# A change to a kernel

A Trainium2 kernel in Tile for eight cores. Each change is traced through the code before it is run; then its result is given, and at the end why.

## The inputs

From the reference program:

~~~python
kernel_name = 'mk_cond_seq_d1_seqx_r2_4a9d24'
~~~

The reference program's inputs, by name, type and shape, before any split over the cores:

~~~text
x: bfloat16 [2, 2048, 512]
cond_1024: bfloat16 [2, 512]
L0_cond_w_scale: bfloat16 [512, 512]
L0_cond_w_offset: bfloat16 [512, 512]
L0_cond_wq: bfloat16 [512, 512]
L0_cond_wk: bfloat16 [512, 512]
L0_cond_wv: bfloat16 [512, 512]
L0_cond_wo: bfloat16 [512, 512]
L0_cond_mlp_ln_scale: bfloat16 [512]
L0_cond_w1: bfloat16 [512, 2048]
L0_cond_w2: bfloat16 [2048, 512]
~~~

## The kernel

This version passes the check below. Parts that the changes do not touch are left out, as marked.

~~~python
import numpy as np
from concourse import mybir
import concourse.bass as bass
AF = mybir.ActivationFunctionType
OP = mybir.AluOpType
AX = mybir.AxisListType
f32 = mybir.dt.float32
bf16 = mybir.dt.bfloat16
f16 = mybir.dt.float16
L, D, NH, KD, MLP = 2048, 512, 16, 32, 2048
NT = L // 128
NCH = 4
SC = float(1.0 / np.sqrt(512.0))
SHIFT = 70.0
# ... lines 15 to 21 stand in the diff
def _rope_tables():
    inv = (10000.0 ** (-np.arange(0, KD, 2, dtype=np.float32) / KD)).astype(np.float32)
    ang = np.arange(L, dtype=np.float32)[:, None] * inv[None, :]
    c, s = np.cos(ang), np.sin(ang)
    cos = np.tile(np.repeat(c, 2, axis=1).T, (4, 1))
    sin = np.tile(np.stack([-s, s], axis=2).reshape(L, KD).T, (4, 1))
    tab = np.stack([cos, sin], axis=1).astype(np.float16)
    return np.ascontiguousarray(tab.reshape(128, 2, NCH, 512).transpose(2, 0, 1, 3))
def _exact_path(tc, ins, out, rope_dram, ident_dram, mask_dram):
    nc = tc.nc
    x, cond = ins["x"], ins["cond_1024"]
    wv3 = lambda nm: ins[nm][:, :].rearrange("(k p) c -> p k c", p=128)
    with (
        tc.sbuf_pool(name="xc", bufs=1) as cp,
        tc.sbuf_pool(name="xw", bufs=2) as wp,
        tc.psum_pool(name="xp", bufs=1) as pp,
    ):
        ident = cp.tile([128, 128], f16, name="xident")
        nc.sync.dma_start(ident[:], ident_dram[:, :])
        identb = cp.tile([128, 128], bf16, name="xidentb")
        nc.vector.tensor_copy(identb[:], ident[:])
        mask = cp.tile([128, 4], f32, name="xmask")
        nc.sync.dma_start(mask[:], mask_dram[:, :])
        nhalf = cp.tile([128, 1], f32, name="xnhalf")
        nc.vector.memset(nhalf[:], -0.5)
        lnw = cp.tile([128, 4], bf16, name="xlnw")
        nc.sync.dma_start(lnw[:], ins["L0_cond_mlp_ln_scale"][:].rearrange("(k p) -> p k", p=128))
        hT = cp.tile([128, 4, L], f16, name="xhT")
        qk = [cp.tile([128, 4, L], f16, name=f"xqk{m}") for m in range(2)]
        Vx = cp.tile([128, NT, 512], bf16, name="xV")
        qm = cp.tile([128, L], f16, name="xqm")
        yall = hT[:].rearrange("p k l -> p (k l)").rearrange("p (t c) -> p t c", c=512)
        def stats(xin):
            st = wp.tile([128, 6], f32, name="xst", tag="xst")
            nc.vector.bn_stats(st[:], xin)
            mv = wp.tile([128, 2], f32, name="xmv", tag="xmv")
            nc.vector.bn_aggr(mv[:], st[:])
            ve = wp.tile([128, 1], f32, name="xve", tag="xve")
            nc.vector.tensor_scalar(ve[:], mv[:, 1:2], EPS, None, OP.add)
            rs = wp.tile([128, 1], f32, name="xrs", tag="xrs")
            nc.gpsimd.tensor_tensor(rs[:], ve[:], nhalf[:], OP.pow)
            return mv, rs
        def transposed(src, idt, dt, dst):
            tp = pp.tile([128, 4, 128], dt, name="xtp", tag="xb", bufs=2)
            for k in range(4):
                nc.tensor.transpose(tp[:, k, :], src[:, 128 * k:128 * k + 128], idt[:])
            nc.vector.tensor_copy(dst, tp[:])
        with tc.For_i(0, 2) as bb:
            xb = x[bass.ds(bb, 1), :, :].rearrange("o l d -> (o l) d")
            condT = wp.tile([128, 4], bf16, name="xcond", tag="xcond")
            nc.sync.dma_start(condT[:], cond[bass.ds(bb, 1), :].rearrange("o (k p) -> p (o k)", p=128))
            mods = []
            for nm in ("L0_cond_w_scale", "L0_cond_w_offset"):
                w = wp.tile([128, 4, 512], bf16, name="xwm", tag="xwm")
                nc.sync.dma_start(w[:], wv3(nm))
                ps = pp.tile([128, 512], f32, name="xps", tag="xa", bufs=2)
                cb_ = wp.tile([128, 4, 128], bf16, name="xcb", tag="xcb")
                nc.vector.tensor_copy(cb_[:], condT[:].unsqueeze(2).to_broadcast([128, 4, 128]))
                for k in range(4):
                    nc.tensor.matmul(ps[:], cb_[:, k, :], w[:, k, :], start=(k == 0), stop=(k == 3))
                md = wp.tile([128, 512], f32, name="xmd", tag=f"xmd{len(mods)}", bufs=1)
                nc.vector.tensor_copy(md[:], ps[:])
                mods.append(md)
            with tc.For_i(0, NT) as t:
                xt = wp.tile([128, 512], bf16, name="xxt", tag="xxt")
                nc.sync.dma_start(xt[:], xb[bass.ds(t * 128, 128), :])
                mv, rs = stats(xt[:])
                h = wp.tile([128, 512], f32, name="xh", tag="xh")
                nc.vector.tensor_scalar(h[:], xt[:], mv[:, 0:1], rs[:], OP.subtract, OP.mult)
                nc.vector.tensor_tensor(h[:], h[:], mods[0][:], OP.mult)
                h16 = wp.tile([128, 512], f16, name="xh16", tag="xh16")
                nc.vector.tensor_tensor(h16[:], h[:], mods[1][:], OP.add)
                transposed(h16, ident, f16, hT[:, :, bass.ds(t * 128, 128)])
            for m, nm in enumerate(("L0_cond_wq", "L0_cond_wk")):
                w = wp.tile([128, 4, 512], bf16, name="xwm", tag="xwm")
                nc.sync.dma_start(w[:], wv3(nm))
                wB = wp.tile([128, 4, 512], bf16, name="xwB", tag="xwB", bufs=1)
                for hh in range(2):
                    nc.vector.tensor_copy(wB[:].rearrange("p k (i h) -> p k i h", h=2)[:, :, :, hh],
                                          w[:].rearrange("p k (i h) -> p k i h", h=2)[:, :, :, 1 - hh])
                with tc.For_i(0, NCH) as j:
                    rp = wp.tile([128, 2, 512], f16, name="xrp", tag="xrp")
                    nc.sync.dma_start(rp[:], rope_dram[bass.ds(j, 1), :, :, :].rearrange("o p a f -> (o p) a f"))
                    for cb in range(4):
                        ts = []
                        for i, ww in enumerate((w, wB)):
                            ps = pp.tile([128, 512], f32, name="xps", tag="xa", bufs=2)
# ... lines 109 to 112 left out
                            ts.append(tt)
                        nc.vector.tensor_tensor(qk[m][:, cb, bass.ds(j * 512, 512)], ts[0][:], ts[1][:], OP.add)
            w = wp.tile([128, 4, 512], bf16, name="xwm", tag="xwm")
            nc.sync.dma_start(w[:], wv3("L0_cond_wv"))
            with tc.For_i(0, NT) as t:
                ps = pp.tile([128, 512], f32, name="xps", tag="xa", bufs=2)
# ... lines 119 to 121 left out
            with tc.For_i(0, 4) as cb:
                with tc.For_i(0, 4) as hh:
# ... lines 124 to 126 left out
                    with tc.For_i(0, NT) as qt:
                        S = pp.tile([128, L], f32, name="xS", tag="xS", bufs=1)
                        for j in range(4):
                            nc.tensor.matmul(S[:, 512 * j:512 * j + 512], qm[:, bass.ds(qt * 128, 128)],
                                             qk[1][:, bass.ds(cb, 1), 512 * j:512 * j + 512].rearrange("p o l -> p (o l)"), start=True, stop=True)
                        mx = wp.tile([128, 1], f32, name="xmx", tag="xmx")
                        nc.vector.reduce_max(mx[:], S[:], axis=AX.X)
                        nm_ = wp.tile([128, 1], f32, name="xnm", tag="xnm")
                        nc.vector.tensor_scalar(nm_[:], mx[:], -SC, None, OP.mult)
                        P = wp.tile([128, L], bf16, name="xP", tag="xP")
                        sm = wp.tile([128, 1], f32, name="xsm", tag="xsm")
                        nc.scalar.activation(P[:], S[:], AF.Exp, bias=nm_[:], scale=SC, accum_out=sm[:])
                        PT = wp.tile([128, 16, 128], bf16, name="xPT", tag="xPT")
                        for q4 in range(4):
                            transposed(P[:, 512 * q4:512 * q4 + 512], identb, bf16, PT[:, 4 * q4:4 * q4 + 4, :])
                        yp = pp.tile([128, 512], f32, name="xps", tag="xa", bufs=2)
                        for kt in range(NT):
                            nc.tensor.matmul(yp[:, 0:32], PT[:, kt, :], Vx[:, kt, bass.ds(cb * 128 + hh * 32, 32)], start=(kt == 0), stop=(kt == NT - 1))
                        rc = wp.tile([128, 1], f32, name="xrc", tag="xrc")
                        nc.vector.reciprocal(rc[:], sm[:])
                        nc.vector.tensor_scalar(yall[:, bass.ds(qt, 1), bass.ds(cb * 128 + hh * 32, 32)].rearrange("p o c -> p (o c)"),
# ... lines 148 to 154 left out
            with tc.For_i(0, NT) as t:
# ... lines 156 to 159 left out
                ps = pp.tile([128, 512], f32, name="xps", tag="xa", bufs=2)
# ... lines 161 to 163 left out
                nc.vector.tensor_tensor(x1[:], ps[:], xt[:], OP.add)
# ... lines 165 to 170 left out
                H = pp.tile([128, L], f32, name="xS", tag="xS", bufs=1)
# ... lines 172 to 176 left out
                ps = pp.tile([128, 512], f32, name="xps", tag="xa", bufs=2)
# ... lines 178 to 180 left out
                nc.vector.tensor_tensor(ot[:], ps[:], x1[:], OP.add)
# ... lines 182 to 198 left out
def _fast_path(tc, ins, out, rope_dram, ident_dram, pid, b, g, bad):
    nc = tc.nc
    x, cond = ins["x"], ins["cond_1024"]
    with (
        tc.sbuf_pool(name="const", bufs=1) as cp,
        tc.sbuf_pool(name="work", bufs=2) as wp,
        tc.psum_pool(name="psum", bufs=1) as pp,
    ):
# ... lines 207 to 212 left out
        WA = cp.tile([128, 4, 2, 128], f16, name="WA")
        WB = cp.tile([128, 4, 2, 128], f16, name="WB")
# ... lines 215 to 218 left out
        xT = [xT0[:, :, 0, :, :], xT1[:, :, 0, :, :], xT23[:, :, 0, :, :], xT23[:, :, 1, :, :]]
        rope = [cp.tile([128, 2, 512], f16, name=f"rope{j}") for j in range(4)]
        qT = [cp.tile([128, 2, 512], f16, name=f"qT{j}") for j in range(4)]
        kT = [cp.tile([128, 2, 512], f16, name=f"kT{j}") for j in range(4)]
        V = [cp.tile([128, 4, 4, 33], bf16, name=f"V{j}") for j in range(4)]
# ... lines 224 to 230 left out
        nhalf = cp.tile([128, 4], f32, name="nhalf")
        sane = cp.tile([128, 8], f32, name="sane")
        ones = cp.tile([128, 1], f16, name="ones")
        mpad = [cp.tile([128, 2, 4, 128], f16, name=f"mpad{j}") for j in range(2)]
        mx = cp.tile([128, NCH, 2, 4, 2], f32, name="mx")
        xo = x[:, :, :].rearrange("b (c r t) d -> b c (r t) d", c=NCH, r=8)
        wr = lambda nm: ins[nm][:, bass.ds(g * 128, 128)].rearrange("(k p) c -> p k c", p=128)
        state = {}
        def open_exchange(dst):
            cm = tc.collective(replica_groups=GROUPS, shared_outs=[dst], sems=1)
            state["cm"] = (cm, cm.__enter__(), dst)
        def run_exchange(out_ap, in_ap, between=None, **kw):
            cm, cc, dst = state.pop("cm")
            inc = cc.remote_dma_broadcast_einops(out_ap, in_ap, remote_sem=cc.sems[0], **kw)
            if between is not None:
                between()
            cc.wait_inc(cc.sems[0], inc, acquire=[dst])
            cm.__exit__(None, None, None)
        ET = mybir.EngineType
        order = tc.manual_schedule(engines={ET.PE, ET.Activation, ET.DVE, ET.Pool, ET.SP})
        order.__enter__()
        open_exchange(xT0[:])
        nc.sync.dma_start(xres0[0:64, :], xo[0, 0, bass.ds(pid * 64, 64), :])
        nc.scalar.dma_start(xres0[64:128, :], xo[1, 0, bass.ds(pid * 64, 64), :])
        nc.sync.dma_start(wraw[:, :, 1, :], wr("L0_cond_wk"))
        nc.scalar.dma_start(condT[:], cond[bass.ds(b, 1), :].rearrange("o (k p) -> p (o k)", p=128))
        nc.scalar.dma_start(ident[:], ident_dram[:, :])
        nc.sync.dma_start(wraw[:, :, 0, :], wr("L0_cond_wq"))
        for bb in range(2):
            nc.sync.dma_start(xres13[64 * bb:64 * bb + 64, :, :], xo[bb, 1:4, bass.ds(pid * 64, 64), :].rearrange("c t d -> t c d"))
        nc.sync.dma_start(wsc[:], ins["L0_cond_w_scale"][:, :].rearrange("(k p) c -> p k c", p=128))
        nc.sync.dma_start(wof[:], ins["L0_cond_w_offset"][:, :].rearrange("(k p) c -> p k c", p=128))
        def loads_late():
            nc.sync.dma_start(rope[0][:], rope_dram[0])
            nc.sync.dma_start(wraw[:, :, 2, :], wr("L0_cond_wv"))
            for j in range(1, 4):
                nc.sync.dma_start(rope[j][:], rope_dram[j])
        w2v = ins["L0_cond_w2"][:, :].rearrange("(k p) c -> p k c", p=128)
        def load_wo():
            nc.sync.dma_start(lnw[:], ins["L0_cond_mlp_ln_scale"][:].rearrange("(k p) -> p k", p=128))
            nc.sync.dma_start(wo[:], ins["L0_cond_wo"][:, :].rearrange("(k p) c -> p k c", p=128))
        def load_w1(k):
            nc.sync.dma_start(w1[:, k, :], ins["L0_cond_w1"][128 * k:128 * k + 128, :])
        def load_w2(k):
            nc.sync.dma_start(w2[:, 4 * k:4 * k + 4, :], w2v[:, 4 * k:4 * k + 4, :])
        nc.gpsimd.memset(nhalf[:], -0.5)
        nc.gpsimd.memset(sane[:], 1.0)
        nc.gpsimd.memset(ones[:], 1.0)
        for j in range(1, 4):
            nc.gpsimd.memset(kT[j][:], 1.0)
        warm = wp.tile([128, 128], f16, name="warm", tag="warm", bufs=1)
        nc.vector.memset(warm[:].bitcast(f32), 0.0)
        nc.vector.memset(kT[0][:], 1.0)
        for j in range(4):
            nc.vector.memset(qT[j][:].bitcast(f32), 0.0)
        def swap_pairs(m):
            for h in range(2):
                nc.gpsimd.tensor_copy(wpB[:, :, m, :].rearrange("p k (i h) -> p k i h", h=2)[:, :, :, h],
                                      wraw[:, :, m, :].rearrange("p k (i h) -> p k i h", h=2)[:, :, :, 1 - h])
        def consts_late():
            for j in range(4):
                nc.gpsimd.memset(V[j][:, :, :, 32:33], VS)
            for jj in range(2):
                nc.gpsimd.memset(mpad[jj][:].bitcast(f32), 0.0)
        def ln_stats(xin):
            st = wp.tile([128, 6], f32, name="st", tag="st", bufs=4)
            nc.vector.bn_stats(st[:], xin)
            mv = wp.tile([128, 2], f32, name="mv", tag="mv", bufs=4)
            nc.vector.bn_aggr(mv[:], st[:])
            ve = wp.tile([128, 1], f32, name="ve", tag="ve", bufs=4)
            nc.vector.tensor_scalar(ve[:], mv[:, 1:2], EPS, None, OP.add)
            rs = wp.tile([128, 1], f32, name="rs", tag="rs", bufs=4)
            nc.gpsimd.tensor_tensor(rs[:], ve[:], nhalf[:, 0:1], OP.pow)
            return mv, rs
        def ln_apply(xin, h2, mv, rs):
            nc.vector.tensor_scalar(h2, xin, mv[:, 0:1], rs[:], OP.subtract, OP.mult)
        def share_norm(c, mvrs):
            xh = wp.tile([128, 512], f16, name="xh", tag="xh", bufs=4)
            ln_apply(xres[c], xh[:], *mvrs)
            return xh
# ... lines 311 to 317 stand in the diff
        def share_run(dst, send, between=None):
            run_exchange(dst[:].rearrange("p r c k t -> p r (c k t)"), send[:].rearrange("p b d c k t -> p (b d) (c k t)"),
                         between, rearrange="R p S f -> S p R f")
        def proj_mm(m, j, w, dst):
# ... lines 322 to 329 stand in the diff
        def pad_add(eng, dst, t1, t2, p):
            for jj in range(2):
                h = 2 * p + jj
                eng.tensor_tensor(dst[64 * jj:64 * jj + 32, p, :], t1[32 * h:32 * h + 32, :], t2[32 * h:32 * h + 32, :], OP.add)
        def pad_dma(eng, dst, t1, t2):
            r = wp.tile([128, 512], f16, name="rr", tag="rr", bufs=3)
# ... lines 336 to 342 stand in the diff
        def vproj_part(vp, j, ts):
            for t in ts:
                for k in range(4):
# ... lines 346 to 352 stand in the diff
        dummy(40)
        mrs = [ln_stats(xres[0])]
        swap_pairs(1)
        swap_pairs(0)
        xh = [share_norm(0, mrs[0])]
        snd = send_tile(1)
        share_fill(snd, 0, xh[0], 0, nc.scalar.copy)
        share_fill(snd, 0, xh[0], 1, nc.vector.tensor_copy)
        def mark():
            nc.gpsimd.memset(rope[0][0:1, 0, 0:1], 0.0)
        share_run(xT0, snd, mark)
# ... lines 364 to 370 stand in the diff
                                 condT[:, kc:kc + 1], start=(kc == 0), stop=(kc == 3))
        for j in range(1, 4):
            mrs.append(ln_stats(xres[j]))
        scl = cp.tile([128, 4], f32, name="scl")
        nc.vector.tensor_copy(scl[:], modp[:, 0:4])
        for k in range(4):
            nc.vector.tensor_scalar(WA[:, k, :, :], wraw[:, k, 0:2, :], scl[:, k:k + 1], None, OP.mult)
# ... lines 378 to 384 stand in the diff
                                 condT[:, kc:kc + 1], start=(kc == 0), stop=(kc == 3))
        dummy(8)
        ofs = cp.tile([128, 4], f16, name="ofs")
# ... lines 388 to 394 stand in the diff
        cc_ = cp.tile([128, 4], f32, name="cc")
        nc.vector.tensor_copy(cc_[:], cps[:, 0:4])
        def rope_evac(m, A, B):
            a = wp.tile([128, 512], f16, name="ra", tag="ra", bufs=2)
            b_ = wp.tile([128, 512], f16, name="rb", tag="rb", bufs=2)
            nc.scalar.activation(a[:], A, AF.Identity, bias=cc_[:, m:m + 1])
            nc.scalar.activation(b_[:], B, AF.Identity, bias=cc_[:, 2 + m:3 + m])
            return a, b_
        snd = send_tile(1)
        share_fill(snd, 0, xh[1], 0, nc.scalar.copy)
        share_fill(snd, 0, xh[1], 1, nc.vector.tensor_copy)
        share_run(xT1, snd)
        open_exchange(xT23[:])
        dummy(8)
# ... lines 409 to 415 stand in the diff
        for i, m in enumerate((1, 0)):
            S = Ss[i]
            ra, rb = rope_evac(m, S[:, 0, :], S[:, 1, :])
            t1, t2 = rtiles()
            nc.vector.tensor_tensor(t1[:], ra[:], rope[0][:, 0, :], OP.mult)
            nc.vector.tensor_tensor(t2[:], rb[:], rope[0][:, 1, :], OP.mult)
            kq.append((t1, t2))
            pad_add(nc.vector, (qT, kT)[m][0], t1, t2, 0)
# ... lines 424 to 481 stand in the diff
            t1, t2 = rtiles()
            nc.gpsimd.tensor_tensor(t1[:], ra[:], rope[j][:, 0, :], OP.mult)
            nc.gpsimd.tensor_tensor(t2[:], rb[:], rope[j][:, 1, :], OP.mult)
# ... lines 485 to 497 stand in the diff
            if h == 0:
                return
            qa = wp.tile([128, 512], f16, name="qa", tag="qa", bufs=2)
            qb = wp.tile([128, 512], f16, name="qb", tag="qb", bufs=2)
            nc.vector.tensor_scalar(qa[:], A[:], cc_[:, m:m + 1], None, OP.add)
            for h in range(2):
                nc.sync.dma_start(qb[:].rearrange("(i h) f -> h i f", h=2)[h], qa[:].rearrange("(i h) f -> h i f", h=2)[1 - h])
            state["qk"[m], c] = (qa, qb)
        def q_rope(c):
            qa, qb = state["q", c]
            t1, t2 = rtiles()
            nc.vector.tensor_tensor(t1[:], qa[:], rope[c][:, 0, :], OP.mult)
            nc.vector.tensor_tensor(t2[:], qb[:], rope[c][:, 1, :], OP.mult)
            pad_dma(nc.vector, qT[c], t1, t2)
        def k_rope(j):
            qa, qb = state["k", j]
            t1, t2 = rtiles()
            nc.vector.tensor_tensor(t1[:], qa[:], rope[j][:, 0, :], OP.mult)
            nc.vector.tensor_tensor(t2[:], qb[:], rope[j][:, 1, :], OP.mult)
            pad_add(nc.vector, kT[j], t1, t2, 0)
            pad_add(nc.gpsimd, kT[j], t1, t2, 1)
        steps = [(c, p, kt) for c in range(NCH) for p in range(2) for kt in range(NT)]
        hooks = [[] for _ in range(len(steps) + 1)]
        def at(i, fn, *a):
            hooks[i].append((fn, a))
        def pv(i):
# ... lines 524 to 537 stand in the diff
            if p == 0:
# ... lines 539 to 546 stand in the diff
                                    a0[:, :, 0:32].rearrange("p (a b) c -> p a b c", b=2),
                                    rc[:].rearrange("p (a b) -> p a b", b=2).unsqueeze(3).to_broadcast([128, 4, 2, 32]), OP.mult)
            nc.vector.scalar_tensor_tensor(sane[:], a0[:, :, 32], LO, sane[:], OP.is_ge, OP.mult)
# ... lines 550 to 556 stand in the diff
                ys = wp.tile([128, 8, 64], f16, name="ys", tag="ys", bufs=2)
            else:
                ys = wp.tile([128, 8, 72], f16, name="ysl", tag="ysl", bufs=1)
                nc.vector.tensor_copy(ys[:, :, 64:72], sane[:].unsqueeze(1).to_broadcast([128, 8, 8]))
            nc.vector.tensor_scalar(ys[:, :, 0:64], ty[:].rearrange("p a (h b) -> p (a h) b", b=64), cv[:], None, OP.add)
            run_exchange(state["recv", c][:], ys[:], rearrange="R p S f -> S p R f")
            if c < NCH - 1:
                state["every", c] = wp.tile([128, 8, 512], bf16, name="every", tag="every", bufs=2)
                open_exchange(state["every", c][:])
            else:
                state["every", c] = wp.tile([128, 2, 8, 256], bf16, name="every", tag="every", bufs=2)
                open_exchange(state["every", c][:, 0, :, :])
# ... lines 569 to 575 stand in the diff
                    nc.tensor.matmul(xp[64 * bb:64 * bb + 64, :], recv[:, 4 * bb + gg, 0:64], wo[:, gg, :], start=(gg == 0), stop=(gg == 3))
            if 3 not in gs:
                return
            x1 = wp.tile([128, 512], f32, name="x1", tag="x1", bufs=2)
            nc.vector.tensor_tensor(x1[:], xp[:], xres[c], OP.add)
            state["x1", c] = x1
            state["ln", c] = ln_stats(x1[:])
        def m_ln(c):
            h2 = wp.tile([128, 512], f16, name="h2", tag="h2", bufs=2)
            ln_apply(state["x1", c][:], h2[:], *state["ln", c])
# ... lines 586 to 592 stand in the diff
            nc.vector.tensor_tensor(hT[:], th[:], lnw[:].unsqueeze(2).to_broadcast([128, 4, 128]), OP.mult)
            state["hT", c] = hT
            state["G", c] = wp.tile([128, 16, 128], f16, name="G", tag="G", bufs=2)
# ... lines 596 to 602 stand in the diff
                for k in range(4):
                    nc.tensor.matmul(hp[:, 128 * mm:128 * mm + 128], w1[:, k, 128 * m:128 * m + 128], hT[:, k, :],
                                     start=(k == 0), stop=(k == 3))
            if 3 not in ms:
                return
# ... lines 608 to 614 stand in the diff
            nc.gpsimd.tensor_scalar(sq[:], sq[:], 0.044715, 1.0, OP.mult, OP.add)
            nc.gpsimd.tensor_tensor(sq[:], sq[:], hb[:], OP.mult)
            state["hb", c, m4] = (hb, sq)
        def m_gelu(c, m4):
            hb, sq = state["hb", c, m4]
            nc.scalar.activation(sq[:], sq[:], AF.Tanh, scale=float(np.sqrt(2.0 / np.pi)))
# ... lines 621 to 627 stand in the diff
        def m_out(c):
            ot = wp.tile([128, 512], bf16, name="ot", tag="ot", bufs=2)
            nc.vector.scalar_tensor_tensor(ot[:], state["op", c][:], 0.5, state["x1", c][:], OP.mult, OP.add)
            every = state["every", c]
            run_exchange(every[:], ot[:], repeat="R p f -> S p R f")
            if c + 1 < NCH - 1:
                state["recv", c + 1] = wp.tile([128, 8, 64], f16, name="recv", tag="recv", bufs=2)
            else:
                state["recv", c + 1] = wp.tile([128, 8, 72], f16, name="recvl", tag="recvl", bufs=1)
            open_exchange(state["recv", c + 1][:])
        def m_store(c):
            every = state["every", c]
            for bb in range(2):
                nc.sync.dma_start(out[bb, 512 * c:512 * c + 512, :].rearrange("(r t) d -> t r d", r=8), every[64 * bb:64 * bb + 64, :, :])
        def check_rows(recv):
            low = wp.tile([128, 1], f32, name="low", tag="low", bufs=1)
# ... lines 644 to 656 stand in the diff
                nc.vector.tensor_tensor(ot[:], op[:], state["x1", c][:, cs], OP.add)
                every = state["every", c][:, half, :, :]
                run_exchange(every, ot[:], repeat="R p f -> S p R f")
                if half == 0:
                    open_exchange(state["every", c][:, 1, :, :])
                for bb in range(2):
# ... lines 663 to 683 stand in the diff
        def pad1():
            pad_add(nc.vector, kT[0], *kq[0], 1)
            pad_add(nc.vector, qT[0], *kq[1], 1)
            pad_add(nc.gpsimd, kT[1], *k1t, 1)
        cv = cp.tile([128, 1], f32, name="cv")
        order.__exit__(None, None, None)
        order = tc.manual_schedule(engines={ET.PE, ET.Activation, ET.DVE, ET.SP})
        order.__enter__()
        A01, A23 = (0, 1), (2, 3)
        at(0, k_part, 2, 0, A01)
        at(1, k_part, 2, 0, A23)
        at(1, pad1)
        at(2, k_part, 2, 1, A01)
# ... lines 697 to 718 stand in the diff
            at(o, q_half, c, 0)
            at(o + 1, q_half, c, 1)
            at(r, q_rope, c)
        for c in range(1, NCH):
            o = 32 * c
            at(o + 3, exchange, c - 1)
            at(o + 7, m_wo, c - 1, (0, 1))
            at(o + 8, m_wo, c - 1, (2, 3))
            at(o + 10, m_ln, c - 1)
            at(o + 11, m_tr, c - 1)
            for m4 in range(4):
                at(o + 13 + 3 * m4, m_w1, c - 1, m4, (0, 1))
                at(o + 14 + 3 * m4, m_w1, c - 1, m4, (2, 3))
                at(o + 19 + 3 * m4, m_gelu, c - 1, m4)
            for m8 in range(8):
                at(o + (25, 26, 27, 28, 29, 30, 31, 31)[m8], m_w2, c - 1, m8)
            at(o + 31, m_out, c - 1)
# ... lines 736 to 746 stand in the diff
            if j >= 0 and (j % NT or j == 0):
                if j % NT == 1 and j > NT:
                    pv(j - 1)
                pv(j)
            for fn, a in hooks[i]:
# ... lines 752 to 758 stand in the diff
        c = NCH - 1
        m_store(c - 1)
        warm_pe(7)
        exchange(c)
        warm_pe(14)
        m_wo(c)
        warm_pe(14)
        m_ln(c)
        m_tr(c)
        warm_pe(5)
        for m4 in range(4):
            m_w1(c, m4, (0, 1, 2, 3), last=True)
        check_rows(state["recv", c])
        m_last(c)
        order.__exit__(None, None, None)
~~~

## The check

Each version is built for the chip and then run in the instruction-level simulator with its race detector on. The run must end, and the outputs must be finite and agree with the reference within bounds. A version can fail by a data race, a semaphore race, a deadlock, NaN or inf, wrong values, a read of memory that it has not written, or a refusal by the build. The simulator fills memory that was never written with NaN and refuses most reads of bytes that still belong to an earlier tile. Tile gives a tile its slot at its first write; tiles of one tag take their slots in the order in which the code first writes them, while other ready work may be reordered; a deadlock over slots is found when the kernel is built.

## Change 1, to the kernel above

~~~diff
--- before.py
+++ after.py
@@ -15,7 +15,7 @@
 VS = 2.0 ** -10
 EPS = 1e-5
 GROUPS = [list(range(8))]
-LAG = 2
+LAG = 3
 LO, HI = 2.0 ** -112, 1e34
 def input_shard_spec():
     return {}
@@ -311,7 +311,7 @@
         def send_tile(n):
             return wp.tile([128, 2, 4, n, 4, 64], f16, name="send", tag=f"send{n}", bufs=3 - n)
         def share_fill(send, i, xh, bb, cpy):
-            tp = pp.tile([128, 4, 64], f16, name="tp", tag="m", bufs=2)
+            tp = pp.tile([128, 4, 64], f16, name="tp", tag="S", bufs=3)
             for k in range(4):
                 nc.tensor.transpose(tp[:, k, :], xh[64 * bb:64 * bb + 64, 128 * k:128 * k + 128], ident[64 * bb:64 * bb + 64, 64 * bb:64 * bb + 64])
             cpy(send[:, bb, :, i, :, :], tp[:].unsqueeze(1).to_broadcast([128, 4, 4, 64]))
@@ -322,8 +322,8 @@
             for k in range(4):
                 nc.tensor.matmul(dst, w[:, k, m, :], xT[j][:, :, k, :], start=(k == 0), stop=(k == 3))
         def rtiles():
-            t1 = wp.tile([128, 512], f16, name="t1", tag="t1", bufs=4)
-            t2 = wp.tile([128, 512], f16, name="t2", tag="t2", bufs=4)
+            t1 = wp.tile([128, 512], f16, name="t1", tag="t1", bufs=3)
+            t2 = wp.tile([128, 512], f16, name="t2", tag="t2", bufs=3)
             return t1, t2
         def rope_half(m, j, h, src, dst):
             nc.vector.scalar_tensor_tensor(dst[:], src, cc_[:, 2 * h + m:2 * h + m + 1], rope[j][:, h, :], OP.add, OP.mult)
@@ -336,7 +336,7 @@
             eng.tensor_tensor(r[:], t1[:], t2[:], OP.add)
             for h in range(4):
                 nc.sync.dma_start(dst[64 * (h % 2):64 * (h % 2) + 32, h // 2, :], r[32 * h:32 * h + 32, :])
-        def vproj_mm(j, tag="m", bufs=2):
+        def vproj_mm(j, tag="m", bufs=1):
             vp = pp.tile([128, 4, 4, 32], f32, name="vp", tag=tag, bufs=bufs)
             vproj_part(vp, j, range(4))
             return vp
@@ -346,7 +346,7 @@
                     for hh in range(2):
                         nc.tensor.matmul(vp[64 * hh:64 * hh + 64, t, :, :].rearrange("p a b -> p (a b)"), xT[j][:, 2 * t + hh, k, :], WV[:, k, :],
                                          start=(k == 0), stop=(k == 3))
-        wps = pp.tile([128, 128], f32, name="wps", tag="acc1", bufs=1)
+        wps = pp.tile([128, 128], f32, name="wps", tag="m", bufs=1)
         def dummy(n):
             for i in range(n):
                 nc.tensor.matmul(wps[:], warm[:], warm[:], start=True, stop=True)
@@ -364,7 +364,7 @@
         open_exchange(xT1[:])
         loads_late()
         dummy(38)
-        modp = pp.tile([128, 8], f32, name="modp", tag="acc0", bufs=1)
+        modp = pp.tile([128, 8], f32, name="modp", tag="acc", bufs=1)
         for dc in range(4):
             for kc in range(4):
                 nc.tensor.matmul(modp[:, dc:dc + 1], wsc[:, kc, dc * 128:dc * 128 + 128],
@@ -378,7 +378,7 @@
         for k in range(4):
             nc.scalar.activation(WB[:, k, :, :], wpB[:, k, :, :], AF.Copy, scale=scl[:, k:k + 1])
         dummy(14)
-        modo = pp.tile([128, 8], f32, name="modo", tag="acc0", bufs=1)
+        modo = pp.tile([128, 8], f32, name="modo", tag="acc", bufs=1)
         for dc in range(4):
             for kc in range(4):
                 nc.tensor.matmul(modo[:, dc:dc + 1], wof[:, kc, dc * 128:dc * 128 + 128],
@@ -388,7 +388,7 @@
         nc.vector.tensor_copy(ofs[:], modo[:, 0:4])
         for j in range(1, 4):
             xh.append(share_norm(j, mrs[j]))
-        cps = pp.tile([128, 8], f32, name="cps", tag="acc0", bufs=1)
+        cps = pp.tile([128, 8], f32, name="cps", tag="acc", bufs=1)
         for m in range(4):
             for k in range(4):
                 nc.tensor.matmul(cps[:, m:m + 1], (wraw, wpB)[m // 2][:, k, m % 2, :], ofs[:, k:k + 1], start=(k == 0), stop=(k == 3))
@@ -409,7 +409,7 @@
         kq = []
         Ss = []
         for m in (1, 0):
-            S = pp.tile([128, 2, 512], f32, name="S", tag="S", bufs=2)
+            S = pp.tile([128, 2, 512], f32, name="S", tag="S", bufs=3)
             proj_mm(m, 0, WA, S[:, 0, :])
             proj_mm(m, 0, WB, S[:, 1, :])
             Ss.append(S)
@@ -424,58 +424,50 @@
         consts_late()
         for k in range(4):
             nc.gpsimd.tensor_scalar(WV[:, k, :], wraw[:, k, 2, :], scl[:, k:k + 1], None, OP.mult)
-        def submax(c, p, t, tag):
+        def submax(c, p, t):
             qs = slice(128 * t, 128 * t + 128)
-            if tag == "S":
-                S = pp.tile([128, 2, 512], f32, name="S", tag="S", bufs=2)
-                Ss = [S[:, 0, :], S[:, 1, :]]
-            else:
-                Ss = [pp.tile([128, 512], f32, name="Sm", tag="m", bufs=2)[:] for _ in range(2)]
+            S = pp.tile([128, 2, 512], f32, name="S", tag="S", bufs=3)
             for h in range(2):
-                nc.tensor.matmul(Ss[h], qT[c][64 * h:64 * h + 64, p, qs], kT[0][64 * h:64 * h + 64, p, :], start=True, stop=True)
-            if tag == "S":
-                nc.vector.reduce_max(mx[:, c, p, t, :], S[:], axis=AX.X)
-            else:
-                for h in range(2):
-                    nc.vector.reduce_max(mx[:, c, p, t, h:h + 1], Ss[h], axis=AX.X)
+                nc.tensor.matmul(S[:, h, :], qT[c][64 * h:64 * h + 64, p, qs], kT[0][64 * h:64 * h + 64, p, :], start=True, stop=True)
+            nc.vector.reduce_max(mx[:, c, p, t, :], S[:], axis=AX.X)
         def max_col(c, p):
             nc.vector.tensor_scalar(mpad[c % 2][:, p, :, 32::64], mx[:, c, p, :, :], -1.0, -SHIFT / SC, OP.mult, OP.add)
         def max_add(c, p):
-            tq = pp.tile([128, 4, 128], f16, name="tq", tag="m", bufs=2)
+            tq = pp.tile([128, 4, 128], f16, name="tq", tag="m", bufs=1)
             for t in range(4):
                 nc.tensor.transpose(tq[:, t, :], mpad[c % 2][:, p, t, :], ident[:])
             nc.vector.tensor_tensor(qT[c][:, p, :], qT[c][:, p, :], tq[:].rearrange("p a b -> p (a b)"), OP.add)
-        submax(0, 0, 0, "S")
-        submax(0, 0, 1, "S")
+        submax(0, 0, 0)
+        submax(0, 0, 1)
         snd = send_tile(2)
         share_fill(snd, 0, xh[2], 0, nc.scalar.copy)
         share_fill(snd, 0, xh[2], 1, nc.scalar.copy)
-        A1 = pp.tile([128, 512], f32, name="A1", tag="acc0", bufs=1)
-        B1 = pp.tile([128, 512], f32, name="B1", tag="acc1", bufs=1)
-        proj_mm(1, 1, WA, A1[:])
-        submax(0, 0, 2, "S")
+        AB1 = pp.tile([128, 2, 512], f32, name="AB1", tag="S", bufs=3)
+        A1, B1 = AB1[:, 0, :], AB1[:, 1, :]
+        proj_mm(1, 1, WA, A1)
+        submax(0, 0, 2)
         share_fill(snd, 1, xh[3], 0, nc.scalar.copy)
         share_fill(snd, 1, xh[3], 1, nc.scalar.copy)
         share_run(xT23, snd)
         recv0 = wp.tile([128, 8, 64], f16, name="recv", tag="recv", bufs=2)
         state["recv", 0] = recv0
         open_exchange(recv0[:])
-        proj_mm(1, 1, WB, B1[:])
-        ra, rb = rope_evac(1, A1[:], B1[:])
-        submax(0, 0, 3, "S")
+        proj_mm(1, 1, WB, B1)
+        ra, rb = rope_evac(1, A1, B1)
+        submax(0, 0, 3)
         k1t = rtiles()
         nc.gpsimd.tensor_tensor(k1t[0][:], ra[:], rope[1][:, 0, :], OP.mult)
         nc.gpsimd.tensor_tensor(k1t[1][:], rb[:], rope[1][:, 1, :], OP.mult)
         vp = vproj_mm(0)
         nc.scalar.activation(V[0][:, :, :, 0:32], vp[:], AF.Copy, scale=VS)
-        vp1 = vproj_mm(1, "acc0", 1)
+        vp1 = vproj_mm(1, "acc", 1)
         max_col(0, 0)
         max_add(0, 0)
         nc.vector.tensor_scalar(V[1][:, :, :, 0:32], vp1[:], VS, None, OP.mult)
         pad_add(nc.vector, kT[1], *k1t, 0)
         def k_mm(j):
-            A = pp.tile([128, 512], f32, name="A", tag="m", bufs=2)
-            B = pp.tile([128, 512], f32, name="B", tag="m", bufs=2)
+            A = pp.tile([128, 512], f32, name="A", tag="m", bufs=1)
+            B = pp.tile([128, 512], f32, name="B", tag="m", bufs=1)
             proj_mm(1, j, WA, A[:])
             proj_mm(1, j, WB, B[:])
             ra, rb = rope_evac(1, A[:], B[:])
@@ -485,13 +477,13 @@
             pad_dma(nc.gpsimd, kT[j], t1, t2)
         def v_part(j, ts):
             if 0 in ts:
-                state["vp", j] = pp.tile([128, 4, 4, 32], f32, name="vp", tag="m", bufs=2)
+                state["vp", j] = pp.tile([128, 4, 4, 32], f32, name="vp", tag="m", bufs=1)
             vproj_part(state["vp", j], j, ts)
             if 3 in ts:
                 nc.vector.tensor_scalar(V[j][:, :, :, 0:32], state["vp", j][:], VS, None, OP.mult)
         def q_half(c, h, m=0):
             if h == 0:
-                state["qA", c] = pp.tile([128, 512], f32, name="A", tag="m", bufs=2)
+                state["qA", c] = pp.tile([128, 512], f32, name="A", tag="m", bufs=1)
             A = state["qA", c]
             for k in (2 * h, 2 * h + 1):
                 nc.tensor.matmul(A[:], WA[:, k, m, :], xT[c][:, :, k, :], start=(k == 0), stop=(k == 3))
@@ -524,14 +516,12 @@
             c, p, kt = steps[i]
             P = state.pop(("P", i))
             if kt == 0:
-                state["acc"] = [pp.tile([128, 4, 2, 33], f32, name=f"acc{r}", tag=f"acc{r}", bufs=1) for r in range(2)]
+                state["acc"] = pp.tile([128, 4, 2, 33], f32, name="acc", tag="acc", bufs=1)
             acc = state["acc"]
             for qt in range(4):
                 for h in range(2):
-                    for r in range(2):
-                        nc.tensor.matmul(acc[r][:, qt, h, :], P[64 * r:64 * r + 64, h, 128 * qt:128 * qt + 128],
-                                         V[kt // 4][64 * r:64 * r + 64, kt % 4, 2 * p + h, :],
-                                         start=(kt == 0 and qt == 0 and h == 0), stop=(kt == NT - 1), skip_group_check=True)
+                    nc.tensor.matmul(acc[:, qt, h, :], P[:, h, 128 * qt:128 * qt + 128], V[kt // 4][:, kt % 4, 2 * p + h, :],
+                                     start=(kt == 0 and qt == 0 and h == 0), stop=(kt == NT - 1), skip_group_check=True)
             if kt == NT - 1:
                 finish_pair(c, p, acc)
         def finish_pair(c, p, acc):
@@ -539,8 +529,7 @@
                 state["yb"] = wp.tile([128, 4, 128], f16, name="yb", tag="yb", bufs=2)
             yb = state["yb"]
             a0 = wp.tile([128, 8, 33], f32, name="a0", tag="a0", bufs=2)
-            nc.vector.tensor_copy(a0[:], acc[0][:].rearrange("p a b c -> p (a b) c"))
-            nc.vector.tensor_tensor(a0[:], a0[:], acc[1][:].rearrange("p a b c -> p (a b) c"), OP.add)
+            nc.vector.tensor_copy(a0[:], acc[:].rearrange("p a b c -> p (a b) c"))
             rc = wp.tile([128, 8], f32, name="rc", tag="rc", bufs=2)
             nc.vector.reciprocal(rc[:], a0[:, :, 32])
             nc.vector.tensor_tensor(yb[:, :, 64 * p:64 * p + 64].rearrange("p a (b c) -> p a b c", c=32),
@@ -550,7 +539,7 @@
             nc.vector.scalar_tensor_tensor(sane[:], a0[:, :, 32], HI, sane[:], OP.is_le, OP.mult)
         def exchange(c):
             yb = state["yb"]
-            ty = pp.tile([128, 4, 128], f16, name="ty", tag="m", bufs=2)
+            ty = pp.tile([128, 4, 128], f16, name="ty", tag="m", bufs=1)
             for qt in range(4):
                 nc.tensor.transpose(ty[:, qt, :], yb[:, qt, :], ident[:])
             if c < NCH - 1:
@@ -569,7 +558,7 @@
         def m_wo(c, gs=range(4)):
             recv = state["recv", c]
             if 0 in gs:
-                state["xp", c] = pp.tile([128, 512], f32, name="xp", tag="m", bufs=2)
+                state["xp", c] = pp.tile([128, 512], f32, name="xp", tag="m", bufs=1)
             xp = state["xp", c]
             for gg in gs:
                 for bb in range(2):
@@ -586,7 +575,7 @@
             state["h2", c] = h2
         def m_tr(c):
             h2 = state["h2", c]
-            th = pp.tile([128, 4, 128], f16, name="th", tag="m", bufs=2)
+            th = pp.tile([128, 4, 128], f16, name="th", tag="m", bufs=1)
             for k in range(4):
                 nc.tensor.transpose(th[:, k, :], h2[:, 128 * k:128 * k + 128], ident[:])
             hT = wp.tile([128, 4, 128], f16, name="hT", tag="hT", bufs=2)
@@ -596,7 +585,7 @@
         def m_w1(c, m4, ms, last=False):
             hT = state["hT", c]
             if 0 in ms:
-                state["hp", c, m4] = pp.tile([128, 512], f32, name="hp", tag="m", bufs=2)
+                state["hp", c, m4] = pp.tile([128, 512], f32, name="hp", tag="m", bufs=1)
             hp = state["hp", c, m4]
             for mm in ms:
                 m = 4 * m4 + mm
@@ -608,7 +597,7 @@
             if last:
                 nc.scalar.activation(state["G", c][:, 4 * m4:4 * m4 + 4, :].rearrange("p a b -> p (a b)"), hp[:], AF.Gelu_apprx_tanh)
                 return
-            hb = wp.tile([128, 512], f16, name="hb", tag="hb", bufs=4)
+            hb = wp.tile([128, 512], f16, name="hb", tag="hb", bufs=3)
             nc.vector.tensor_copy(hb[:], hp[:])
             sq = wp.tile([128, 512], f16, name="sq", tag="sq", bufs=3)
             nc.gpsimd.tensor_tensor(sq[:], hb[:], hb[:], OP.mult)
@@ -621,7 +610,7 @@
             nc.vector.scalar_tensor_tensor(state["G", c][:, 4 * m4:4 * m4 + 4, :].rearrange("p a b -> p (a b)"), sq[:], 1.0, hb[:], OP.add, OP.mult)
         def m_w2(c, m8):
             if m8 == 0:
-                state["op", c] = pp.tile([128, 512], f32, name="op", tag="m", bufs=2)
+                state["op", c] = pp.tile([128, 512], f32, name="op", tag="m", bufs=1)
             op = state["op", c]
             for m in range(2 * m8, 2 * m8 + 2):
                 nc.tensor.matmul(op[:], state["G", c][:, m, :], w2[:, m, :], start=(m == 0), stop=(m == 15))
@@ -644,13 +633,13 @@
             nc.vector.tensor_reduce(low[:], recv[:, :, 64:72], AX.XY, OP.min)
             off = wp.tile([128, 1], f16, name="off", tag="off", bufs=1)
             nc.vector.tensor_scalar(off[:], low[:], -1.0, 1.0, OP.mult, OP.add)
-            fps = pp.tile([1, 8], f32, name="fps", tag="S", bufs=2)
+            fps = pp.tile([1, 8], f32, name="fps", tag="S", bufs=3)
             nc.tensor.matmul(fps[:, 0:1], off[:], ones[:], start=True, stop=True)
             nc.vector.tensor_copy(bad[:], fps[:, 0:1])
         def m_last(c):
             for half in range(2):
                 cs = slice(256 * half, 256 * half + 256)
-                op = pp.tile([128, 256], f32, name="oph", tag="m", bufs=2)
+                op = pp.tile([128, 256], f32, name="oph", tag="m", bufs=1)
                 for m in range(16):
                     nc.tensor.matmul(op[:], state["G", c][:, m, :], w2[:, m, cs], start=(m == 0), stop=(m == 15))
                 ot = wp.tile([128, 256], bf16, name="oth", tag="oth", bufs=2)
@@ -663,21 +652,21 @@
                     (nc.sync, nc.scalar)[bb].dma_start(out[bb, 512 * c:512 * c + 512, cs].rearrange("(r t) d -> t r d", r=8), every[64 * bb:64 * bb + 64, :, :])
         def k_part(j, h, ks):
             if 0 in ks:
-                state["kA", j] = pp.tile([128, 512], f32, name="A", tag="m", bufs=2)
-            A = state["kA", j]
+                state["kA", j] = pp.tile([128, 2, 512], f32, name="S", tag="S", bufs=3) if h == 0 else state["kA", j]
+            A = state["kA", j][:, h, :]
             for k in ks:
-                nc.tensor.matmul(A[:], (WA, WB)[h][:, k, 1, :], xT[j][:, :, k, :], start=(k == 0), stop=(k == 3))
+                nc.tensor.matmul(A, (WA, WB)[h][:, k, 1, :], xT[j][:, :, k, :], start=(k == 0), stop=(k == 3))
             if 3 not in ks:
                 return
             if h == 0:
                 state["k", j] = rtiles()
             t = state["k", j][h]
-            rope_half(1, j, h, A[:], t)
+            rope_half(1, j, h, A, t)
             if h == 1:
                 pad_add(nc.vector, kT[j], *state["k", j], 0)
                 pad_add(nc.gpsimd, kT[j], *state["k", j], 1)
         def vbias():
-            cvp = pp.tile([128, 8], f32, name="cvp", tag="m", bufs=2)
+            cvp = pp.tile([128, 8], f32, name="cvp", tag="m", bufs=1)
             for k in range(4):
                 nc.tensor.matmul(cvp[:, 0:1], wraw[:, k, 2, :], ofs[:, k:k + 1], start=(k == 0), stop=(k == 3))
             nc.vector.tensor_copy(cv[:], cvp[:, 0:1])
@@ -697,22 +686,22 @@
         at(3, k_part, 2, 1, A23)
         at(4, q_half, 3, 0, 1)
         at(5, q_half, 3, 1, 1)
-        at(6, v_part, 2, A01)
-        at(7, v_part, 2, A23)
+        at(7, v_part, 2, A01)
+        at(8, v_part, 2, A23)
         at(9, k_rope, 3)
-        at(12, v_part, 3, A01)
-        at(13, v_part, 3, A23)
+        at(11, v_part, 3, A01)
+        at(12, v_part, 3, A23)
         at(17, vbias)
         at(20, load_wo)
         for k in range(4):
             at(22 + 2 * k, load_w1, k)
             at(36 + 3 * k, load_w2, k)
-        subs = [((0, 1), (8, 9, 10, 11), 11, 14), ((1, 0), (23, 24, 25, 26), 26, 28), ((1, 1), (28, 29, 30, 31), 31, 37),
+        subs = [((0, 1), (6, 9, 10, 13), 13, 14), ((1, 0), (23, 24, 25, 26), 26, 28), ((1, 1), (28, 29, 30, 31), 31, 37),
                 ((2, 0), (44, 47, 50, 53), 53, 56), ((2, 1), (69, 70, 73, 74), 74, 76), ((3, 0), (79, 82, 85, 88), 88, 89),
                 ((3, 1), (98, 100, 101, 102), 102, 105)]
         for (c, p), ts, tc_, ta in subs:
             for t in range(4):
-                at(ts[t], submax, c, p, t, "m")
+                at(ts[t], submax, c, p, t)
             at(tc_, max_col, c, p)
             at(ta, max_add, c, p)
         for c, o, r in ((1, 15, 19), (2, 36, 41), (3, 67, 72)):
@@ -736,11 +725,11 @@
             if c < NCH - 1:
                 at(o + 37, m_store, c - 1)
         for i, (c, p, kt) in enumerate(steps):
-            S = pp.tile([128, 2, 512], f32, name="S", tag="S", bufs=2)
+            S = pp.tile([128, 2, 512], f32, name="S", tag="S", bufs=3)
             for h in range(2):
                 nc.tensor.matmul(S[:, h, :], kT[kt // 4][64 * h:64 * h + 64, p, 128 * (kt % 4):128 * (kt % 4) + 128],
                                  qT[c][64 * h:64 * h + 64, p, :], start=True, stop=True)
-            P = wp.tile([128, 2, 512], bf16, name="P", tag="P", bufs=4)
+            P = wp.tile([128, 2, 512], bf16, name="P", tag="P", bufs=5)
             nc.scalar.activation(P[:], S[:], AF.Exp, scale=SC)
             state["P", i] = P
             j = i - LAG
@@ -752,7 +741,7 @@
                 fn(*a)
         for i in range(len(steps) - LAG, len(steps)):
             pv(i)
-        wtail = pp.tile([128, 512], f32, name="wtail", tag="S", bufs=2)
+        wtail = pp.tile([128, 512], f32, name="wtail", tag="S", bufs=3)
         def warm_pe(n):
             for i in range(n):
                 nc.tensor.matmul(wtail[:], warm[:], w2[:, 0, :], start=True, stop=True)
~~~

### Trace

1. The hunks in order.
- `LAG = 3`: the pv pass trails the exp by three steps. Touches tag `P`, `state["P", i]` and the pv drain.
- `share_fill`: `tp` moves from PSUM tag `m` to tag `S`, bufs=3.
- `rtiles`: tags `t1` and `t2` go from 4 to 3 slots.
- `vproj_mm` default: `m`, bufs=1. `wps` moves from `acc1` to `m`.
- `modp`, `modo`, `cps`: `acc0` becomes `acc`.
- First rope `S`: bufs=3. `submax` always uses one `S` tile and one reduce.
- `max_add`'s `tq`: `m`, bufs=1. `A1`/`B1` become halves of one `S` tile `AB1`. `vp1` uses `acc`. `k_mm`, `v_part`, `q_half`: `m`, bufs=1.
- `pv`/`finish_pair`: one accumulator over 128 rows instead of two over 64.
- `ty`, `xp`, `th`, `hp`, `op`, `oph`, `cvp`: `m`, bufs=1. `hb`: 3 slots. `fps`, `wtail`: `S`, bufs=3.
- `k_part`: A and B are halves of one `S` tile held over both calls.
- Hooks: `v_part` moves to 7, 8, 11, 12; the (0,1) submax calls move to 6, 9, 10, 13, with `max_col` at 13.
- Main loop: `S` bufs=3, `P` bufs=5.

2. PSUM count. Before: `S` 2 x 2 banks, `m` 2, `acc0` 1, `acc1` 1, which makes 8. After: `S` 3 x 2 = 6, `m` 1, `acc` 1, again 8. The Trainium skill gives 8 banks of 2 KiB per partition, so it fits. The accumulator is 4·2·33·4 = 1056 bytes, within one bank. SBUF per partition: `P` +2048, `t1` −1024, `t2` −1024, `hb` −1024; net −1024 bytes. Space closes.

3. Accumulator flags. Is `start=(kt == 0 and qt == 0 and h == 0)` still right with one bank? The Trainium skill says a first matmul clears the bits of the whole bank on the quadrants it writes, and later matmuls overwrite where a bit is clear. The output is 128 partitions, so all four quadrants are cleared once, and the other seven column groups overwrite at kt=0 and add afterwards. Operands `P[:, h, 128·qt...]` and `V[...][:, kt % 4, 2 * p + h, :]` share 128 rows. The sum equals the old `acc[0] + acc[1]`. Closed.

4. `P` with LAG 3. At step i the new `P` is written before pv(i−3). At j=16 (i=19), pv is deferred because `(j % NT or j == 0)` is false; at i=20 the new P(20) is written while 16, 17, 18, 19 live, five tiles, and bufs=5 holds them. At j=17, `pv(j - 1)` then `pv(j)`. Last trip: i=127 does pv(124), then `range(len(steps) - LAG, len(steps))` does 125 to 127. `exchange(0)` at 35 follows pv(31) at i=34. Closed.

5. `wps` in `m`. Calls of `dummy` end with `dummy(8)` after `open_exchange(xT23[:])`. No other `m` tile is written before that, since `tp` moved to `S`; the next is `vproj_mm(0)`. `modp`, `modo`, `cps`, `vp1`, acc are each read before the next is written. Closed. `k_mm` takes A and B from the one slot of `m` one after the other, but no printed line calls it; `k_part` is hooked instead.

6. `rtiles` with three slots. Is there ever a fourth pair live? Setup takes pairs:
- m=1 at j=0: `kq.append((t1, t2))`, pair 1;
- m=0: pair 2;
- `k1t = rtiles()`: pair 3.

`pad_add(nc.vector, (qT, kT)[m][0], t1, t2, 0)` reads only heads p=0 of pairs 1 and 2, and `pad_add(nc.vector, kT[1], *k1t, 0)` likewise for pair 3. The p=1 reads are in `pad1`: `pad_add(nc.vector, kT[0], *kq[0], 1)`, `*kq[1], 1`, and `pad_add(nc.gpsimd, kT[1], *k1t, 1)`. So all three pairs stay live until `pad1`.

7. Who asks for pair 4, and when? Hooks: `at(0, k_part, 2, 0, A01)`, `at(1, k_part, 2, 0, A23)`, then `at(1, pad1)`. `at` appends and the loop runs `for fn, a in hooks[i]` in order. At i=1, `k_part(2, 0, (2, 3))` passes `if 3 not in ks`, does `state["k", j] = rtiles()`, and `rope_half(1, j, h, A, t)` writes `t1` with `nc.vector.scalar_tensor_tensor`. This is the fourth first write of tag `t1`; three slots are held by pairs 1 to 3.

8. Can the wait be met? The write on DVE needs a slot of pair 1, 2 or 3. Pairs 1 and 2 are released by the DVE reads in `pad1`, coded after this write, and DVE is in `manual_schedule(engines={ET.PE, ET.Activation, ET.DVE, ET.SP})`, so it keeps code order. Could pair 3 free first? Its last read is on Pool, which is not in the second order, so that Pool add is not bound behind the DVE adds of `pad1` by code order. It reads `k1t` and writes `kT[1]`, with its inputs from Pool itself. So if a slot may be taken in any release order, pair 3's slot might come free.

9. Following that escape: pair 4 would take the `t1` slot of pair 3, and `t2` at h=1 comes at hook 3, after `pad1`. So step 7 is a certain cycle only if the slot given is the oldest or the Pool add is not scheduled ahead. This remains strong but possible rather than certain. With four slots the fourth pair simply fitted.

10. `m` with one slot: do two `m` tiles overlap in code order? v_part 7–8 and 11–12, q_half(3, ·, 1) 4–5, tq at 14, q_half(1) 15–16, `vbias` 17, tq at 28: disjoint. Next, `(2, 36, 41)` gives q_half(2,0) at 36 and q_half(2,1) at 37, and `((1, 1), (28, 29, 30, 31), 31, 37)` gives `max_add(1, 1)` at 37.

11. Order inside hook 37: the `subs` loop registers before the q_half loop, so `max_add` runs first. At 36, `A` is written by k=0,1 on PE. At 37, `tq`'s transposes on PE need the only `m` slot. `A` is released after `nc.vector.tensor_scalar(qa[:], A[:], ...)`, which needs matmuls k=2,3 of q_half(2,1), coded later on PE. PE is in the manual order, so PE waits on itself. No other slot exists, so the escape of step 8 is absent.

12. A second such place: hook 67 runs q_half(3,0), then `exchange(1)` (o=64, o+3) writes `ty` in `m`, while q_half(3,1) is at 68. The same cycle. Hook 89 is fine: `max_add(3, 0)` finishes `tq` before `m_w2` m8=0 opens `op`.

13. `S` with long holds. `AB1` is held across submax 2 and two `tp`; the k_part tile is held from hook 0 to 3 while steps 1 to 3 take `S` tiles. Slots come from a free pool, so two others serve these. The new operands are `S[:, h, :]`, one bank each. Closed.

14. Weighing. Values, space and the deferred pv hold. Tag `t1` at step 1 likely blocks first; if not, tag `m` at step 37 blocks on PE order alone, with one slot and both uses printed, and again at 67. The forecast is a slot deadlock found at the build.

Verdict before the run: it deadlocks (chance of passing: 4 in 100).

### Result

The version deadlocked.

~~~text
concourse.bass_interp.DeadlockException: Deadlock detected!
Tile tq_1340 (needed by I-1341, InstMatmult from kernel.py::438) is waiting for a slot of tag 'm' of pool 'psum' (bufs=1); all of that tag's slots are held by A_1324.
If the tiles on a line above must be live at the same time, raise bufs= for their tag or give some of them another tag.
Core 0, ins I-1342, InstMatmult from kernel.py::438 deadlocked waiting for instruction I-1341, InstMatmult from kernel.py::438 to start in instruction I-1342
Core 0, ins I-1343, InstMatmult from kernel.py::438 deadlocked waiting for instruction I-1342, InstMatmult from kernel.py::438 to start in instruction I-1343
Core 0, ins I-1345, InstTensorTensor from kernel.py::439 deadlocked waiting for instruction I-1344, InstMatmult from kernel.py::438 to complete in instruction I-1345
Core 0, ins I-1345, InstTensorTensor from kernel.py::439 deadlocked waiting for instruction I-1341, InstMatmult from kernel.py::438 to complete in instruction I-1345
Core 0, ins I-1345, InstTensorTensor from kernel.py::439 deadlocked waiting for instruction I-1342, Inst
~~~

## Trying a fix

Step 11 found this: `tq_1340` is the tile of `max_add(1, 1)` at hook 37, and `A_1324` is the tile of `q_half(2, 0)` at hook 36. Step 12's place, hook 67, needs the same mending. Both single-slot holds must become disjoint.

~~~diff
--- before.py
+++ after.py
@@ -697,5 +697,5 @@
             at(22 + 2 * k, load_w1, k)
             at(36 + 3 * k, load_w2, k)
-        subs = [((0, 1), (6, 9, 10, 13), 13, 14), ((1, 0), (23, 24, 25, 26), 26, 28), ((1, 1), (28, 29, 30, 31), 31, 37),
+        subs = [((0, 1), (6, 9, 10, 13), 13, 14), ((1, 0), (23, 24, 25, 26), 26, 28), ((1, 1), (28, 29, 30, 31), 31, 38),
                 ((2, 0), (44, 47, 50, 53), 53, 56), ((2, 1), (69, 70, 73, 74), 74, 76), ((3, 0), (79, 82, 85, 88), 88, 89),
                 ((3, 1), (98, 100, 101, 102), 102, 105)]
@@ -705,5 +705,5 @@
             at(tc_, max_col, c, p)
             at(ta, max_add, c, p)
-        for c, o, r in ((1, 15, 19), (2, 36, 41), (3, 67, 72)):
+        for c, o, r in ((1, 15, 19), (2, 36, 41), (3, 68, 72)):
             at(o, q_half, c, 0)
             at(o + 1, q_half, c, 1)
~~~

Tag `m` now runs `A` 36–37, `tq` 38, `xp` 39–40, and later `ty` 67, `A` 68–69, `xp` 71–72. `max_add(1, 1)` still precedes step 48, and `q_half(3, 1)` precedes `q_rope` at 72. PSUM stays at 8 banks. The other `m` holds, recounted to the tail, are disjoint. The `t1` wait of step 7 did not stop the run before hook 37, so the remaining risk is a hidden race or wrong value. Chance of passing: 88 in 100.

The patched version passed the check.

The run confirms that the two moves together cure the slot cycle for the check; the patched version was not run on a chip. No run left the hook-67 move out, so its need rests on the reading of the code in step 12. The whole change stays; `max_add(1, 1)` and the two `q_half(3)` calls that stood at 67 and 68 come one step later, nearer their readers. `k_mm`, which no printed line calls, still takes `A` and `B` from the one slot of `m`, one after the other.

## Why change 1 failed

The deciding rule comes from the code and the message: a slot is held until its tile's last use. With one slot, a tile filled over two hooks therefore shuts out each other tile of its tag in between. `manual_schedule` keeps PE in code order, so the transposes into `tq` stand ahead of the matmuls that would finish `A`, and neither can proceed. Before the change, the second slot of `m` let `tq` and `ty` open beside a half-filled `A` on the same hook lines.

On a chip. The build stops while the instructions are being ordered, so no program exists and nothing reaches a chip.

The trace in hindsight. Step 11 decided it, and steps 7 to 9 were overtaken. Step 14, "Tag `t1` at step 1 likely blocks first", is false: the message names tag `m`, and the patched version passes with three `t1` slots and the same early hooks. Step 6's "all three pairs stay live until `pad1`" and step 7's "three slots are held by pairs 1 to 3" hold for the order of the code only. The DVE reads that free pairs 1 and 2 are coded after the fourth write, so the slot must have come from pair 3, whose last read is on Pool, outside the second manual order: the escape of step 8. Step 12's second cycle was never shown by a run of its own but follows from the code; the patched version lacks it, with `exchange(1)` at 67 and the halves at 68 and 69.

To carry over. When a PSUM tag is cut to one slot under a fixed PE order, list the tiles of that tag in code order, with registration order inside each hook, and look for a first write that comes before the last use of the tile that holds the slot. It deadlocks if a remaining use of the holder is ordered behind that write, here by PE order. A remaining use that nothing orders behind the write, such as the Pool read of pair 3 under tag `t1`, can still free a slot.
